# A change to a kernel

A Trainium2 kernel in Tile. Each change is traced through the code before it is run; then its result is given, and at the end why.

## The inputs

From the reference program:

~~~python
kernel_name = 'mk_macaron_d1_jaxref_r4_5a853a'
_drawn_inputs = setup_inputs
def setup_inputs(seed: int=0):
    np.random.seed(seed)
    _w = jnp.asarray
    def _L0_attn_setup():
        import jax, jax.numpy as jnp
        import numpy as np
        B, S, D, H = (2, 512, 256, 16)
        HD = D // H
        key = jax.random.key(seed)
        ks = jax.random.split(key, 5)
        return {'x': jax.random.normal(ks[0], (B, S, D), dtype=jnp.float32), 'qkv_w': jax.random.normal(ks[1], (3 * D, D), dtype=jnp.float32) * (1.0 / np.sqrt(D)), 'qkv_b': jax.random.normal(ks[2], (3 * D,), dtype=jnp.float32) * 0.02, 'proj_w': jax.random.normal(ks[3], (D, D), dtype=jnp.float32) * (1.0 / np.sqrt(D)), 'proj_b': jax.random.normal(ks[4], (D,), dtype=jnp.float32) * 0.02}
    _L0_attn_in = _L0_attn_setup()
    def _L0_ffn_setup():
        import jax, jax.numpy as jnp
        import numpy as np
        TOP_K = 4
        CAP_FACTOR = 4
        def swiglu(x, w1, w2, w3):
            return jax.nn.silu(x @ w1) * (x @ w3) @ w2
        key = jax.random.key(seed)
        ks = jax.random.split(key, 8)
        B, S, D, H, E = (2, 512, 256, 128, 32)
        Hs = 2 * H
        sd = lambda *sh: 1.0 / np.sqrt(sh[-2])
        x = jax.random.normal(ks[0], (B, S, D), dtype=jnp.float32)
        Wg = jax.random.normal(ks[1], (D, E), dtype=jnp.float32) * (1.0 / np.sqrt(D))
        W1 = jax.random.normal(ks[2], (E, D, H), dtype=jnp.float32) * (1.0 / np.sqrt(D))
        W3 = jax.random.normal(ks[3], (E, D, H), dtype=jnp.float32) * (1.0 / np.sqrt(D))
        W2 = jax.random.normal(ks[4], (E, H, D), dtype=jnp.float32) * (1.0 / np.sqrt(H))
        Ws1 = jax.random.normal(ks[5], (D, Hs), dtype=jnp.float32) * (1.0 / np.sqrt(D))
        Ws3 = jax.random.normal(ks[6], (D, Hs), dtype=jnp.float32) * (1.0 / np.sqrt(D))
        Ws2 = jax.random.normal(ks[7], (Hs, D), dtype=jnp.float32) * (1.0 / np.sqrt(Hs))
        return {'x': x, 'Wg': Wg, 'W1': W1, 'W2': W2, 'W3': W3, 'Ws1': Ws1, 'Ws2': Ws2, 'Ws3': Ws3}
    _L0_ffn_in = _L0_ffn_setup()
    _d = {'L0_attn_x': _L0_attn_in['x'], 'L0_attn_qkv_w': _L0_attn_in['qkv_w'], 'L0_attn_qkv_b': _L0_attn_in['qkv_b'], 'L0_attn_proj_w': _L0_attn_in['proj_w'], 'L0_attn_proj_b': _L0_attn_in['proj_b'], 'L0_ffn_Wg': _L0_ffn_in['Wg'], 'L0_ffn_W1': _L0_ffn_in['W1'], 'L0_ffn_W2': _L0_ffn_in['W2'], 'L0_ffn_W3': _L0_ffn_in['W3'], 'L0_ffn_Ws1': _L0_ffn_in['Ws1'], 'L0_ffn_Ws2': _L0_ffn_in['Ws2'], 'L0_ffn_Ws3': _L0_ffn_in['Ws3']}
    _x0 = _d['L0_attn_x']
    _d['L0_attn_x'] = jax.random.normal(jax.random.fold_in(jax.random.key(seed), 1), (1, 4096, 256), dtype=_x0.dtype)
    del _x0
    return _d
def setup_inputs(seed=0):
    import zlib
    import numpy as np
    out = dict(_drawn_inputs(seed))
    spreads = {}
    factors = {'L0_attn_proj_b': 3.162}
    for name, (base, spread) in spreads.items():
        noise = np.random.default_rng([zlib.crc32(name.encode()), seed]).standard_normal(out[name].shape)
        drawn = base * np.exp(spread * noise) if base else spread * noise
        out[name] = jnp.asarray(drawn.astype(out[name].dtype))
    for name, factor in factors.items():
        out[name] = (out[name] * factor).astype(out[name].dtype)
    return out
~~~

## The kernel

This version passes the check below. Parts that the changes do not touch are left out, as marked.

~~~python
from contextlib import ExitStack
import concourse.bass as bass
import concourse.tile as tile
from concourse import mybir
from concourse._compat import with_exitstack
from concourse.bass_isa import ReduceOp
from concourse.masks import make_identity, make_upper_triangular
F32 = mybir.dt.float32
I32 = mybir.dt.int32
U32 = mybir.dt.uint32
AF = mybir.ActivationFunctionType
ALU = mybir.AluOpType
AX = mybir.AxisListType
PSUM = bass.MemoryType.PSUM
DRAM = bass.MemoryType.DRAM
P = 128
T = 4096
D = 256
NT = T // P
NC = D // P
EPS = 1e-5
NH = 16
HD = 16
HP = 32
NG = NH * HP // P
HG = NH // NG
HV = HD + 1
QB = 512
QT = QB // P
NQB = T // QB
SCALE = 0.25
SAFE = 60.0
E = 32
K = 4
H = 128
HS = 256
CAP = 4 * T * K // E
S0 = 512
LOW = 256
BO = 128
NOV = 24
NOVMAX = 112
NSLOT = E * S0 + NOVMAX * BO
CLEARED = E * S0 + NOV * BO
LATER = (3, 4, 5, 6)
PIECES = 24
RW = D + 2 * K
KR = K + 1
BIG = float(1 << 20)
ORDERED = {getattr(mybir.EngineType, n) for n in ("PE", "Activation", "DVE", "SP")}
@with_exitstack
def kernel_body(
    ctx: ExitStack,
    tc: tile.TileContext,
    x: bass.AP,
    wqkv: bass.AP,
    bqk: bass.AP,
    bv: bass.AP,
    wproj: bass.AP,
    bproj: bass.AP,
    wg: bass.AP,
    wexp: bass.AP,
    ws13: bass.AP,
    ws2: bass.AP,
    out: bass.AP,
):
    nc = tc.nc
    const = ctx.enter_context(tc.tile_pool(name="const", bufs=1))
    dram = ctx.enter_context(tc.tile_pool(name="dram", bufs=1, space=DRAM))
    x_in = x.rearrange("b (t p) d -> p (b t) d", p=P)
    x_out = out.rearrange("b (t p) d -> p (b t) d", p=P)
    xgs = [dram.tile([NSLOT + P, RW], F32, name=f"xg{i}") for i in range(2)]
    ys = dram.tile([NSLOT + T * KR, D], F32, name="ys")
    by_token = ys[NSLOT:, :].rearrange("(t p k) d -> p t k d", p=P, k=KR)
    x1 = dram.tile([T, D], F32, name="x1")
    x1_at = x1[:].rearrange("(t p) d -> p t d", p=P)
    xTd = dram.tile([len(LATER), P, NC * QB], F32, name="xTd")
    qd = dram.tile([NQB, NG // 2, 2 * HG, HV, QB], F32, name="qd")
    ident = const.tile([P, P], F32, name="ident")
    make_identity(nc, ident[:])
    before = const.tile([P, P], F32, name="before")
    make_upper_triangular(nc, before[:], val=1.0, diag=False)
    ones = const.tile([P, P], F32, name="ones")
    nc.gpsimd.memset(ones[:], 1.0)
    def iota(name, shape, pattern, base, step):
        t = const.tile(shape, F32, name=name)
        nc.gpsimd.iota(
            t[:], pattern, base=base, channel_multiplier=step, allow_small_or_imprecise_dtypes=True
        )
        return t
# ... lines 91 to 95 left out
    first = const.tile([P, E], F32, name="first")
    nc.vector.tensor_scalar(first[:], iota_e[:], float(S0), None, ALU.mult)
    zeros = const.tile([P, RW], F32, name="zeros")
    nc.vector.memset(zeros[:], 0.0)
    wg_sb = const.tile([P, NC, E], F32, name="wg_sb")
    nc.scalar.dma_start(wg_sb[:], wg.rearrange("(c p) e -> p c e", p=P))
    ws13_sb = const.tile([P, NC, 2 * HS], F32, name="ws13_sb")
    nc.scalar.dma_start(ws13_sb[:], ws13.rearrange("(c p) h -> p c h", p=P))
    ws2_sb = const.tile([P, HS // P, D], F32, name="ws2_sb")
    nc.scalar.dma_start(ws2_sb[:], ws2.rearrange("(c p) d -> p c d", p=P))
    wproj_sb = const.tile([P, NG // 2, D], F32, name="wproj_sb")
# ... lines 107 to 113 left out
    bqk_sb = const.tile([P, 2 * NG], F32, name="bqk_sb")
    nc.scalar.dma_start(bqk_sb[:], bqk)
    def normalize(pool, xt, xn, n, on_act=False):
        mv = pool.tile([P, n, 2], F32, tag="mv", name="mv")
        for i in range(n):
            st = pool.tile([P, 6], F32, tag="st", name="st")
            nc.vector.bn_stats(st[:], xt[:, i, :])
            nc.vector.bn_aggr(mv[:, i, :], st[:])
        ve = pool.tile([P, n], F32, tag="ve", name="ve")
        nc.vector.tensor_scalar(ve[:], mv[:, :, 1], EPS, None, ALU.add)
        r = pool.tile([P, n], F32, tag="r", name="r")
        r2 = pool.tile([P, n], F32, tag="r2", name="r2")
        nc.vector.tensor_scalar(
            r2[:].bitcast(I32), ve[:].bitcast(I32), 1, None, ALU.arith_shift_right
        )
        nc.vector.tensor_scalar(
            r[:].bitcast(I32), r2[:].bitcast(I32), -1.0, float(0x5F3759DF), ALU.mult, ALU.add
        )
        for _ in range(3):
            nc.vector.scalar_tensor_tensor(r2[:], r[:], -0.5, r[:], ALU.mult, ALU.mult)
            nc.vector.tensor_mul(r2[:], r2[:], ve[:])
            nc.vector.scalar_tensor_tensor(r[:], r2[:], 1.5, r[:], ALU.add, ALU.mult)
        yield
        if on_act:
            nc.vector.scalar_tensor_tensor(r2[:], mv[:, :, 0], -1.0, r[:], ALU.mult, ALU.mult)
        for i in range(n):
            if on_act:
                nc.scalar.activation(
                    xn[i], xt[:, i, :], AF.Identity, bias=r2[:, i : i + 1], scale=r[:, i : i + 1]
                )
            else:
                nc.vector.tensor_scalar(
                    xn[i], xt[:, i, :], mv[:, i, 0:1], r[:, i : i + 1], ALU.subtract, ALU.mult
                )
    def turned(pm, xn, n, xT, copy):
        for c in range(NC):
            for i0 in range(0, n, QT):
                tp = pm.tile([P, QB], F32, tag="m", name="tp")
                for i in range(QT):
                    nc.tensor.transpose(
                        tp[:, i * P : (i + 1) * P], xn[i0 + i][:, c * P : (c + 1) * P], ident[:]
                    )
                copy(xT[:, c, i0 * P : (i0 + QT) * P], tp[:])
                yield
    class Layer:
        def __init__(self, index, keep, n, copy):
            self.index, self.n, self.copy = index, n, copy
            self.xg = xgs[index]
            self.nch = NT // n
            self.wk = keep.tile([P, NT, K], F32, name=f"wk{index}")
            self.sidx = keep.tile([P, NT, K], I32, name=f"sidx{index}")
            for name, m in (("count", E), ("held", E), ("total", 1), ("shift", E)):
                t = keep.tile([P, m], F32, name=f"{name}{index}")
                nc.vector.memset(t[:], 0.0)
                setattr(self, name, t)
            self.given = keep.tile([P, 3, self.nch, E], F32, name=f"given{index}")
        def route(self, ch, xt, pool, pm):
            n, t0 = self.n, ch * self.n
            count, held, total, shift = self.count, self.held, self.total, self.shift
            chunk = slice(t0, t0 + n)
            shape = [P, n, E]
            def tile(shape, name, dtype=F32, bufs=1):
                return pool.tile(shape, dtype, tag=name, name=name, bufs=bufs)
            def over_e(a):
                return a.unsqueeze(2).to_broadcast(shape)
            def over_t(a):
                return a.unsqueeze(1).to_broadcast(shape)
            xr = tile([P, n, RW], "xr", bufs=3 if self.index == 0 else 2)
            xT = tile([P, NC, n * P], "xT", bufs=self.nch if self.index == 0 else 1)
            self.xT = xT
            rows = [xr[:, i, 0:D] for i in range(n)]
            yield from normalize(pool, xt, rows, n, on_act=self.index == 0)
            yield
            yield from turned(pm, rows, n, xT, self.copy)
            lg = pm.tile([P, n, E], F32, tag="m", name="lg")
            for t in range(n):
# ... lines 190 to 201 left out
            nc.scalar.activation(sc[:], sc[:], AF.Exp)
            yield
            den = tile([P, n], "den_e")
            nc.vector.tensor_reduce(den[:], sc[:], AX.X, ALU.add)
            nc.vector.reciprocal(den[:], den[:])
            nc.vector.tensor_tensor(sc[:], sc[:], over_e(den[:]), ALU.mult)
            top = tile([P, n, 8], "top")
            idx = tile([P, n, 8], "idx", U32)
            for t in range(n):
                nc.vector.max(top[:, t, :], sc[:, t, :])
                nc.vector.max_index(idx[:, t, :], top[:, t, :], sc[:, t, :])
            nc.vector.tensor_scalar(
                xr[:, :, D + K :], iota_y[:, :n, :], float(t0 * P * KR), None, ALU.add
            )
            idxf = xr[:, :, D : D + K]
            nc.vector.tensor_copy(idxf, idx[:, :, 0:K])
            yield
            hot = [tile(shape, f"hot{k}") for k in range(K)]
            mask = tile(shape, "mask")
# ... lines 221 to 226 left out
            nc.vector.tensor_add(mask[:], mask[:], hot[3][:])
            yield
            pos_ps = pm.tile([P, 2, n, E], F32, tag="m", name="pos_ps")
            for i, lhs in ((0, ones), (1, before)):
# ... lines 231 to 243 left out
            nc.vector.tensor_add(pos[:], cum[:, 0:n, :], pos_ps[:, 1])
            yield
            need = tile([P, E], "need")
            nc.vector.tensor_scalar(need[:], count[:], float(BO - 1 - S0), 0.0, ALU.add, ALU.max)
            needi = tile([P, E], "needi", I32)
            nc.vector.tensor_copy(needi[:], need[:])
            nc.vector.tensor_scalar(
# ... lines 251 to 270 left out
            over = tile(shape, "over")
            nc.vector.tensor_scalar(over[:], pos[:], float(CAP), BIG, ALU.is_ge, ALU.mult)
            nc.vector.tensor_tensor(over[:], over[:], over_t(first[:]), ALU.add)
            step = tile(shape, "step")
            nc.vector.scalar_tensor_tensor(
                step[:], pos[:], float(S0), over_t(behind[:]), ALU.is_ge, ALU.mult
            )
            nc.vector.tensor_add(over[:], over[:], step[:])
            nc.vector.tensor_tensor(step[:], pos[:], over_t(full[:]), ALU.is_ge)
            nc.vector.tensor_tensor(step[:], step[:], over_t(anew[:]), ALU.mult)
            nc.vector.tensor_add(over[:], over[:], step[:])
            nc.vector.tensor_add(pos[:], pos[:], over[:])
            nc.vector.tensor_scalar(full[:], number, 0.0, None, ALU.is_gt)
            nc.vector.tensor_mul(full[:], full[:], anew[:])
            nc.vector.tensor_add(shift[:], shift[:], full[:])
            nc.vector.tensor_copy(held[:], need[:])
            yield
            slot = tile([P, n, K], "slot")
            for k in range(K):
                nc.vector.tensor_mul(hot[k][:], hot[k][:], pos[:])
                nc.vector.tensor_reduce(slot[:, :, k], hot[k][:], AX.X, ALU.add)
            beyond = tile([P, n, K], "beyond")
            nc.vector.tensor_scalar(beyond[:], slot[:], BIG, -BIG, ALU.is_ge, ALU.mult)
            nc.vector.tensor_add(self.sidx[:, chunk, :], slot[:], beyond[:])
            nc.vector.tensor_scalar(beyond[:], slot[:], BIG, 0.5, ALU.is_lt, ALU.mult)
            nc.vector.tensor_mul(self.wk[:, chunk, :], top[:, :, 0:K], beyond[:])
            group = f"scatter{self.index}"
            for t in range(n):
                for k in range(K):
                    ins = nc.gpsimd.indirect_dma_start(
                        out=self.xg[:],
                        out_offset=bass.IndirectOffsetOnAxis(
                            ap=self.sidx[:, t0 + t, k : k + 1], axis=0
                        ),
                        in_=xr[:, t, :],
                        in_offset=None,
                    ).ins
                    tc.declare_no_dep(ins, group=group, reason="rows of their own")
                    tc.add_to_no_dep_group(group, ins)
            yield
        def shared(self, ch, xt, xT, pool, pm):
            nh = HS // P
            for i0 in range(0, self.n, QT):
                hT = pool.tile([P, nh, QB], F32, tag="shT", name="shT")
                for hc in range(nh):
                    u = pool.tile([P, QB], F32, tag="u", name="u")
                    for j in range(2):
                        ps = pm.tile([P, QB], F32, tag="m", name="sh_ps")
                        h0 = j * HS + hc * P
                        for c in range(NC):
                            nc.tensor.matmul(
                                ps[:],
                                ws13_sb[:, c, h0 : h0 + P],
                                xT[:, c, i0 * P : (i0 + QT) * P],
                                start=(c == 0),
                                stop=(c == NC - 1),
                            )
                        if j == 0:
                            th = pool.tile([P, QB], F32, tag="th", name="th")
                            nc.scalar.activation(th[:], ps[:], AF.Tanh, scale=0.5)
                            nc.vector.scalar_tensor_tensor(
                                u[:], th[:], 1.0, ps[:], ALU.add, ALU.mult
                            )
                        else:
                            nc.vector.tensor_mul(hT[:, hc, :], u[:], ps[:])
                        yield
                for i in range(0, QT, 2):
                    o = pm.tile([P, 2, D], F32, tag="m", name="so")
                    for j in range(2):
                        for hc in range(nh):
                            nc.tensor.matmul(
                                o[:, j, :],
                                hT[:, hc, (i + j) * P : (i + j + 1) * P],
                                ws2_sb[:, hc, :],
                                start=(hc == 0),
                                stop=(hc == nh - 1),
                            )
                    t = i0 + i
                    nc.vector.scalar_tensor_tensor(
                        xt[:, t : t + 2, :], o[:], 0.25, xt[:, t : t + 2, :], ALU.mult, ALU.add
                    )
                    yield
            t0 = ch * self.n
            nc.sync.dma_start(by_token[:, t0 : t0 + self.n, K, :], xt[:])
        def shared_half(self, xt, xT, t0, pool, pm, bufs=3):
            nh = HS // P
            made = []
            for hc in range(nh):
                pair = []
                for j in range(2):
                    ps = pm.tile([P, QB], F32, tag="m", name="sh_ps")
# ... lines 362 to 371 left out
                th = pool.tile([P, QB], F32, tag="th", name="th", bufs=2 * bufs - 2)
                nc.scalar.activation(th[:], pair[0][:], AF.Tanh, scale=0.5)
                made.append((th, *pair))
            yield
            hT = pool.tile([P, nh, QB], F32, tag="shT", name="shT", bufs=bufs)
            for hc, (th, h1, h3) in enumerate(made):
                u = pool.tile([P, QB], F32, tag="u", name="u")
                nc.vector.scalar_tensor_tensor(u[:], th[:], 1.0, h1[:], ALU.add, ALU.mult)
                nc.vector.tensor_mul(hT[:, hc, :], u[:], h3[:])
            yield
            for i in range(0, QT, 2):
                o = pm.tile([P, 2, D], F32, tag="m", name="so")
# ... lines 384 to 393 left out
                nc.vector.scalar_tensor_tensor(part, o[:], 0.25, part, ALU.mult, ALU.add)
            nc.sync.dma_start(by_token[:, t0 : t0 + QT, K, :], xt)
            yield
        def low(self, pool):
            least = pool.tile([P, 1], F32, name="least", bufs=1)
            nc.vector.tensor_reduce(least[:], self.count[:], AX.X, ALU.min)
            flag = pool.tile([P, 1], I32, name="low", bufs=1)
            nc.vector.tensor_scalar(flag[:], least[:], float(LOW), None, ALU.is_lt)
            return flag
        def clear_low(self, pool):
            n = LOW // P
            shape = [P, E, n]
            at = pool.tile(shape, F32, name="at", bufs=1)
            nc.gpsimd.iota(
                at[:],
                [[0, E], [P, n]],
                base=0,
# ... lines 411 to 413 left out
            row = pool.tile(shape, F32, name="low_row", bufs=1)
# ... lines 415 to 421 left out
            count = self.count[:].unsqueeze(2).to_broadcast(shape)
            nc.vector.tensor_tensor(at[:], at[:], count, ALU.is_lt)
            nc.vector.tensor_scalar(at[:], at[:], float(NSLOT), None, ALU.mult)
            nc.vector.tensor_add(row[:], row[:], at[:])
            away = pool.tile([P, 1], F32, name="low_away", bufs=1)
            nc.vector.tensor_scalar(away[:], iota_p[:], float(NSLOT), None, ALU.add)
            rowi = pool.tile([P, E * n], I32, name="low_rowi", bufs=1)
# ... lines 429 to 431 left out
            for i in range(E * n):
                nc.gpsimd.indirect_dma_start(
                    out=self.xg[:],
                    out_offset=bass.IndirectOffsetOnAxis(ap=rowi[:, i : i + 1], axis=0),
                    in_=zeros[:],
                    in_offset=None,
                )
        def experts(self, low=None):
            if low is not None:
                few = nc.values_load(low[0:1, 0:1], min_val=0, max_val=1)
                with tc.If(few > 0), tc.tile_pool(name="low", bufs=1) as pool:
                    self.clear_low(pool)
            with (
                tc.tile_pool(name=f"expert{self.index}", bufs=3, reuse_waits="tile") as pool,
                tc.tile_pool(name=f"ps_t{self.index}", bufs=2, space=PSUM) as ps_t,
                tc.tile_pool(name=f"ps_h{self.index}", bufs=4, space=PSUM) as ps_h,
                tc.tile_pool(name=f"ps_o{self.index}", bufs=2, space=PSUM) as ps_o,
# ... lines 449 to 462 left out
        def share_out(self, pool, pm, scratch):
            def tile(n, name, dtype=F32, pool=pool):
                name = f"{name}_{self.index}"
                return pool.tile([P, n], dtype, tag=name, name=name, bufs=1)
            self.wrow = tile(NOVMAX, "wrow", I32)
            self.eb = tile(NOVMAX, "eb")
            self.more = tile(1, "more", I32)
            nc.vector.tensor_scalar(self.more[:], self.total[:], float(NOV), None, ALU.is_gt)
            whole = tile(1, "whole", I32, scratch)
            nc.vector.tensor_copy(whole[:], iota_p[:])
            nc.vector.tensor_scalar(
# ... lines 474 to 482 left out
            for h in range(self.nch // nch):
                columns = tile(3, f"columns{h}")
                for i in range(3):
                    tp = pm.tile([P, P], F32, tag="m", name="given_ps")
# ... lines 487 to 493 left out
                nc.vector.tensor_scalar(member[:], iota_b[:], columns[:, 0:1], None, ALU.is_ge)
                nc.vector.tensor_scalar(inside[:], iota_b[:], end[:], None, ALU.is_lt)
                nc.vector.tensor_mul(member[:], member[:], inside[:])
                halves.append((member, columns))
            ps = pm.tile([P, NOVMAX], F32, tag="m", name="eb_ps")
# ... lines 499 to 511 left out
        def clear_rest(self, pool, ps_t, halves):
            nch = P // E
            taken = pool.tile([P, nch, E], F32, tag="taken", name="taken", bufs=1)
# ... lines 515 to 521 left out
            tp = ps_t.tile([P, P], F32, tag="tp", name="taken_ps")
            nc.tensor.transpose(tp[:], taken[:].rearrange("p c e -> p (c e)"), ident[:])
            ps = ps_t.tile([P, NOVMAX], F32, tag="tp", name="limit_ps")
            for h, (member, columns) in enumerate(halves):
                limit = pool.tile([P, 1], F32, tag="limit", name="limit", bufs=1)
# ... lines 527 to 534 left out
            full = pool.tile([P, NOVMAX], F32, tag="full", name="full", bufs=1)
            nc.vector.tensor_scalar(full[:], iota_b[:], float(BO), iota_p[:], ALU.mult, ALU.add)
            row = pool.tile([P, NOVMAX], F32, tag="row", name="row", bufs=1)
            nc.vector.tensor_scalar(row[:], full[:], float(E * S0), None, ALU.add)
            nc.vector.tensor_tensor(full[:], full[:], ps[:], ALU.is_lt)
            nc.vector.tensor_scalar(full[:], full[:], float(NSLOT), None, ALU.mult)
            nc.vector.tensor_add(row[:], row[:], full[:])
            away = pool.tile([P, 1], F32, tag="away", name="away", bufs=1)
            nc.vector.tensor_scalar(away[:], iota_p[:], float(NSLOT), None, ALU.add)
            rowi = pool.tile([P, NOVMAX], I32, tag="rowi", name="rowi", bufs=1)
            nc.vector.tensor_scalar(rowi[:], row[:], away[:], None, ALU.min)
            for b in range(NOV, NOVMAX):
                nc.gpsimd.indirect_dma_start(
                    out=self.xg[:],
                    out_offset=bass.IndirectOffsetOnAxis(ap=rowi[:, b : b + 1], axis=0),
                    in_=zeros[:],
                    in_offset=None,
# ... lines 552 to 554 left out
            def weights(i):
                if i < len(blocks):
                    made.append(self.load_weights(*blocks[i], pool))
            def rows(i):
                if i < len(blocks):
                    made[i].update(self.load_rows(*blocks[i], pool))
# ... lines 561 to 574 left out
        def load_weights(self, kind, i, pool):
            tag = "w" if kind == "expert" else "wb"
            w = pool.tile([P, 2 * NC * H + D], F32, tag=tag, name=tag, bufs=4)
            if kind == "expert":
                nc.sync.dma_start(w[:], wexp[i * P : (i + 1) * P, :])
            else:
                nc.gpsimd.indirect_dma_start(
                    out=w[:],
                    out_offset=None,
                    in_=wexp,
                    in_offset=bass.IndirectOffsetOnAxis(ap=self.wrow[:, i : i + 1], axis=0),
                )
            return {"w": w}
        def load_rows(self, kind, i, pool):
            if kind == "expert":
                n, r, e = S0 // P, i * S0, float(i)
            else:
                n, r, e = 1, E * S0 + i * BO, self.eb[:, i : i + 1]
            tag = "xb" if n > 1 else "xbb"
            xb = pool.tile([P, n, RW], F32, tag=tag, name=tag)
            parts = n if kind == "expert" and i == 0 else 1
            rows = self.xg[r : r + n * P, :].rearrange("(p i) d -> p i d", p=P)
            for a in range(0, n, n // parts):
# ... lines 598 to 600 left out
        def turn(self, b, pool, ps_t):
            n, xb = b["n"], b["xb"]
            xT = pool.tile([P, NC, S0], F32, tag="xT", name="xT", bufs=2)
            for c in range(NC):
                tp = ps_t.tile([P, S0], F32, tag="tp", name="xbt_ps")
# ... lines 606 to 609 left out
                if c % 2:
                    nc.vector.tensor_copy(xT[:, c, : n * P], tp[:, : n * P])
                else:
                    nc.scalar.copy(xT[:, c, : n * P], tp[:, : n * P])
            pair = pool.tile([P, S0 // P, K], F32, tag="pair", name="pair")
# ... lines 615 to 617 left out
            to = pool.tile([P, S0 // P], F32, tag="to", name="to")
            nc.vector.tensor_reduce(to[:, :n], pair[:, :n], AX.X, ALU.add)
            toi = pool.tile([P, S0 // P], I32, tag="toi", name="toi", bufs=12)
            slot = iota_s[:] if n > 1 else iota_p[:]
            nc.vector.scalar_tensor_tensor(
                toi[:, :n], slot, float(b["r"]), to[:, :n], ALU.add, ALU.max
            )
            b["xT"], b["toi"] = xT, toi
        def first_half(self, b, pool, ps_h):
            w, xT, n = b["w"], b["xT"], b["n"]
            h = []
            for j in range(2):
                ps = ps_h.tile([P, S0], F32, tag="h", name="h")
# ... lines 631 to 639 left out
            s1 = pool.tile([P, S0], F32, tag="s1", name="s1", bufs=2)
            nc.scalar.activation(s1[:, : n * P], h[0][:, : n * P], AF.Silu)
            hT = pool.tile([P, S0], F32, tag="hT", name="hT", bufs=2)
            nc.vector.tensor_mul(hT[:, : n * P], s1[:, : n * P], h[1][:, : n * P])
            b["hT"] = hT
        def second_half(self, b, pool, ps_o):
            w2, hT, n = b["w"][:, 2 * NC * H :], b["hT"], b["n"]
            yb = pool.tile([P, S0 // P, D], F32, tag="yb", name="yb", bufs=6)
            group = f"send{self.index}"
            for i0 in range(0, n, 2):
                m = min(2, n - i0)
                o = ps_o.tile([P, 2, D], F32, tag="o", name="o")
# ... lines 652 to 655 left out
                if i0 % 4:
                    nc.scalar.copy(yb[:, i0 : i0 + m, :], o[:, :m, :])
                else:
                    nc.vector.tensor_copy(yb[:, i0 : i0 + m, :], o[:, :m, :])
            for i in range(n):
                ins = nc.gpsimd.indirect_dma_start(
                    out=ys[:],
                    out_offset=bass.IndirectOffsetOnAxis(ap=b["toi"][:, i : i + 1], axis=0),
                    in_=yb[:, i, :],
                    in_offset=None,
# ... lines 666 to 668 left out
        def finished(self, pool, t, xt):
            y = pool.tile([P, KR, D], F32, tag="y", name="y")
            nc.sync.dma_start(y[:], by_token[:, t, :, :])
            self.add_up(y, t, xt)
        def add_up(self, y, t, xt):
            for k in range(K):
                nc.vector.scalar_tensor_tensor(
                    xt,
                    y[:, k, :],
                    self.wk[:, t, k : k + 1],
                    y[:, K, :] if k == 0 else xt,
                    ALU.mult,
                    ALU.add,
                )
    def first_front(layer, keep):
        n = layer.n
        with (
            tc.tile_pool(name="front", bufs=2) as pool,
            tc.tile_pool(name="ps_f", bufs=8, space=PSUM) as pm,
            tc.manual_schedule(engines=ORDERED),
        ):
            rows = 8
            zero = pool.tile([P, rows * RW], F32, name="zero", bufs=1)
            nc.vector.memset(zero[:], 0.0)
            nch = layer.nch
            xts = [
                pool.tile([P, n, D], F32, tag="x", name="xt", bufs=nch) for _ in range(nch)
            ]
            def load(ch, m):
                for i in range(0, n, m):
                    t = ch * n + i
                    nc.sync.dma_start(xts[ch][:, i : i + m, :], x_in[:, t : t + m, :])
# ... lines 701 to 716 left out
            )
            routes = [layer.route(ch, xts[ch], pool, pm) for ch in range(nch)]
            xTs = []
            def go_on(ch, pieces):
                for _ in range(pieces):
                    next(routes[ch])
            turns = NC * n // QT
            def norm(ch):
                go_on(ch, 2)
                xTs.append(layer.xT)
            def halves():
                for h in range(NT // QT):
                    ch, i = divmod(h, n // QT)
                    yield layer.shared_half(
                        xts[ch][:, i * QT : (i + 1) * QT, :],
                        xTs[ch][:, :, i * QB : (i + 1) * QB],
                        h * QT,
                        pool,
                        pm,
                    )
            half = halves()
            late = []
            def finish():
                while late:
                    next(late.pop(0))
            norm(0)
            go_on(0, turns)
            norm(1)
            for ch in range(nch):
# ... lines 746 to 749 left out
                go_on(ch, 2)
                one, two = (next(half), next(half)) if ch > 0 else (iter(()), iter(()))
                next(one, None)
                go_on(ch, 3)
                next(one, None)
                next(two, None)
                if ch + 2 < nch:
                    norm(ch + 2)
                next(one, None)
                next(two, None)
                if ch > 0:
                    late.append(two)
            flag = layer.low(keep)
            layer.share_out(keep, pm, pool)
            for it in half:
                next(it)
                next(it)
                finish()
                late.append(it)
            finish()
        return flag
    def projections(layer, side):
        keep, kT, v = side
        norm = keep.tile([P, 2, NQB], F32, name="norm")
        sums = keep.tile([P, NC, NQB], F32, name="sums")
        with (
            tc.tile_pool(name="proj", bufs=2, reuse_waits="tile") as pool,
            tc.tile_pool(name="ps_p", bufs=8, space=PSUM) as pm,
            tc.manual_schedule(engines=ORDERED),
        ):
            wqk_sb = pool.tile([P, NC, 2, NG // 2, P], F32, name="wqk_sb", bufs=1)
# ... lines 781 to 791 left out
            bias_sb = pool.tile([P, 2, NG // 2], F32, name="bias_sb", bufs=1)
            swapped = pool.tile([P, 2 * NG], F32, name="swapped", bufs=1)
# ... lines 794 to 799 left out
            high_half = pool.tile([P, 1], F32, name="high_half", bufs=1)
# ... lines 801 to 805 left out
            one_row = pool.tile([P, 1], F32, name="one_row", bufs=1)
            nc.vector.tensor_scalar(one_row[:], behind[:], SCALE, None, ALU.mult)
            wv_sb = pool.tile([P, NC, NH, HD], F32, name="wv_sb", bufs=1)
# ... lines 809 to 815 left out
            bv_sb = pool.tile([1, NH, HD], F32, name="bv_sb", bufs=1)
            nc.scalar.dma_start(bv_sb[:], bv.rearrange("o (h r) -> o h r", r=HP)[:, :, :HD])
            bproj_sb = pool.tile([P, D], F32, name="bproj_sb", bufs=1)
            nc.scalar.dma_start(bproj_sb[:], bproj.to_broadcast([P, D]))
            nc.vector.memset(v[:, :, :, HD : HD + 1], 1.0)
            def fetch(t):
                y = pool.tile([P, KR, D], F32, tag="y", name="y", bufs=6)
                nc.sync.dma_start(y[:], by_token[:, t, :, :])
                return y
            ys_of = {}
            def begin(c):
                xt = pool.tile([P, QT, D], F32, tag="x", name="xt")
# ... lines 828 to 831 left out
                xn = pool.tile([P, QT, D], F32, tag="xn", name="xn")
                rows = [xn[:, i, :] for i in range(QT)]
                for _ in normalize(pool, xt, rows, QT):
                    pass
                nc.gpsimd.tensor_tensor(
                    xt[:], xt[:], bproj_sb[:].unsqueeze(1).to_broadcast([P, QT, D]), ALU.add
# ... lines 838 to 840 left out
            def queries_or_keys(c, i, xT):
# ... lines 842 to 850 left out
                part = pool.tile([P, NG // 2, QB], F32, tag="q", name="q", bufs=3)
                for h in range(NG // 2):
                    ps = pm.tile([P, QB], F32, tag="m", name="qk_ps")
# ... lines 854 to 865 left out
                    sq = pool.tile([P, QB], F32, tag="sq", name="sq", bufs=NG)
# ... lines 867 to 876 left out
            def norms(c, i, squares):
                ps = pm.tile([P, QB], F32, tag="m", name="sq_ps")
                for h in range(NG // 2):
                    nc.tensor.matmul(
                        ps[h * 2 * HP : (h + 1) * 2 * HP, :],
                        of_half,
                        squares[h][:],
                        start=True,
                        stop=True,
                    )
                nc.vector.tensor_reduce(norm[:, i, c : c + 1], ps[:], AX.X, ALU.max)
            def values(c, xT):
                for t in range(0, QT, 2):
                    ps = pm.tile([P, 2, D], F32, tag="m", name="v_ps")
                    for a in range(2):
# ... lines 892 to 898 left out
                        for cc in range(NC):
# ... lines 900 to 905 left out
                            )
                    t0 = c * QT + t
                    nc.scalar.copy(
                        v[:, t0 : t0 + 2, :, 0:HD],
                        ps[:].rearrange("p a (h r) -> p a h r", r=HD),
                    )
# ... lines 912 to 914 left out
            for c in range(NQB):
                xT = pool.tile([P, NC, QB], F32, tag="xT", name="xT")
                sums_of = iter([sums[:, cc, c : c + 1] for cc in range(NC)])
                for _ in turned(
# ... lines 919 to 922 left out
                    lambda out, ps: nc.scalar.activation(
                        out, ps, AF.Identity, accum_out=next(sums_of)
                    ),
                ):
                    pass
                q2 = queries_or_keys(c, 0, xT)
                if c + 1 < NQB:
# ... lines 930 to 935 left out
            most = small.tile([P, 3], F32, name="most")
            nc.vector.tensor_reduce(most[:, 0:2], norm[:], AX.X, ALU.max)
            mean_in = small.tile([P, NC], F32, name="mean_in")
            nc.vector.tensor_reduce(mean_in[:], sums[:], AX.X, ALU.add)
            nc.vector.tensor_scalar(mean_in[:], mean_in[:], 1.0 / T, None, ALU.mult)
            ps = pm.tile([P, NG // 2], F32, tag="m", name="kmean_ps")
# ... lines 942 to 950 left out
            mean = small.tile([P, NG // 2], F32, name="mean")
            nc.vector.tensor_add(mean[:], ps[:], bias_sb[:, 1, :])
            nc.vector.tensor_mul(mean[:], mean[:], mean[:])
            ps = pm.tile([P, 1], F32, tag="m", name="mean_ps")
# ... lines 955 to 963 left out
            bound = small.tile([P, 2], F32, name="bound")
# ... lines 965 to 968 left out
            top = small.tile([P, 2], F32, name="top")
            nc.gpsimd.partition_all_reduce(top[:], bound[:], P, ReduceOp.max)
            shift = small.tile([P, 1], F32, name="shift")
            nc.vector.tensor_scalar(shift[:], top[:, 0:1], -1.0, SAFE, ALU.mult, ALU.add)
            nc.vector.tensor_scalar(shift[:], shift[:], 0.0, -4 * SAFE, ALU.min, ALU.max)
            low = small.tile([P, 1], F32, name="low")
            nc.vector.tensor_sub(low[:], shift[:], top[:, 1:2])
            within = small.tile([P, 1], F32, name="within")
            nc.vector.tensor_scalar(within[:], low[:], -SAFE, None, ALU.is_ge)
            flag = small.tile([P, 1], I32, name="flag")
# ... lines 979 to 982 left out
    def read_queries(q, b, g):
        for j in range(HG):
            nc.sync.dma_start(q[j * HP : j * HP + HV, :], qd[b, g // 2, 2 * j + g % 2])
    def take_maxima(kT):
        with (
            tc.tile_pool(name="maxima", bufs=2, reuse_waits="tile") as pool,
            tc.tile_pool(name="ps_x", bufs=3, space=PSUM) as ps_x,
        ):
            for b in range(NQB):
                for g in range(NG):
                    q = pool.tile([P, QB], F32, tag="q", name="q")
                    nc.vector.memset(q[:], 0.0)
                    read_queries(q, b, g)
                    most = pool.tile([P, QB], F32, tag="most", name="most")
                    for t in range(QT):
                        neg = pool.tile([P, P], F32, tag="neg", name="neg")
                        nc.gpsimd.memset(neg[:], 0.0)
                        for j in range(HG):
                            rows = slice(j * HP, (j + 1) * HP)
                            part = pool.tile([P, NQB // 2], F32, tag="part", name="part")
                            for i in range(NQB // 2):
                                ps = ps_x.tile([P, 2, QB], F32, tag="s", name="max_ps")
# ... lines 1005 to 1020 left out
                        tp = ps_x.tile([P, P], F32, tag="m", name="neg_ps", bufs=1)
# ... lines 1022 to 1029 left out
    class Banks:
        RING = 6
        def __init__(self, pool):
            self.all = pool.tile([P, self.RING + 2, QB], F32, name="banks")
            self.next = 0
            self.turn = 0
            self.over = False
            self.lent = 0
        def acc(self):
            return self.all[:, self.RING + self.turn, :]
        def other(self):
            return self.RING + 1 - self.turn
        def tile(self, shape, dtype, tag, name):
            self.lent = 1
            if self.over:
                self.next = (self.next + 1) % (self.RING + 2)
            bank = self.all[:, self.next if self.over else self.other(), :]
            n = 1
            for m in shape[1:]:
                n *= m
            names = "abcd"[: len(shape) - 1]
            sizes = dict(zip(names, shape[1:]))
            return bank[:, :n].rearrange(f"p ({' '.join(names)}) -> p {' '.join(names)}", **sizes)
        def scores(self):
            n = HG
            banks, runs = [], []
            if not self.lent:
                banks.append(self.other())
                runs.append([0])
                n -= 1
            self.lent = max(0, self.lent - 1)
            ring = [(self.next + i) % self.RING for i in range(n)]
            self.next = (self.next + n) % self.RING
            for i, k in enumerate(ring):
                banks.append(k)
                if i >= 2 and len(runs[-1]) == 1 and k == ring[i - 1] + 1:
                    runs[-1].append(len(banks) - 1)
                else:
                    runs.append([len(banks) - 1])
            return banks, runs
    def attention(layer, kT, v, shift, keep):
# ... lines 1071 to 1073 left out
        with (
            tc.tile_pool(name="attend", bufs=2, reuse_waits="tile") as pool,
            tc.tile_pool(name="ps_a", bufs=1, space=PSUM) as ps_a,
            tc.manual_schedule(engines=ORDERED),
        ):
            pm = Banks(ps_a)
            nc.vector.memset(pm.all[:, Banks.RING :, :], 0.0)
            q_tiles = [pool.tile([P, QB], F32, name=f"q{i}", bufs=1) for i in range(3)]
            for q in q_tiles:
                nc.vector.memset(q[:], 0.0)
            def load_queries(b, g):
                q = q_tiles[(b * NG + g) % 3]
                read_queries(q, b, g)
                qs[b, g] = q
            def shift_queries(b, g):
                q = qs[b, g]
                nc.vector.tensor_scalar(q[:], q[:], shift[:], None, ALU.add)
            def load_x(b):
                xs[b] = pool.tile([P, QT, D], F32, tag="x", name="xq")
                nc.sync.dma_start(xs[b][:], x1_at[:, b * QT : (b + 1) * QT, :])
            def scores(b, g, t):
                banks, runs = pm.scores()
                q = qs[b, g]
                for j in range(HG):
                    rows = slice(j * HP, (j + 1) * HP)
                    nc.tensor.matmul(
                        pm.all[:, banks[j], :],
                        kT[rows, g, t * P : (t + 1) * P],
                        q[rows, :],
                        start=True,
                        stop=True,
                    )
                ex = pool.tile([P, HG, QB], F32, tag="ex", name="ex", bufs=3)
                for run in runs:
                    i, k, n = run[0], banks[run[0]], len(run)
                    nc.scalar.activation(
                        ex[:, i : i + n, :], pm.all[:, k : k + n, :], AF.Exp, scale=SCALE
                    )
                return ex
# ... lines 1113 to 1128 left out
            def divide(n, b, g, acc):
                o = pool.tile([P, QB], F32, tag="o", name="o")
                nc.vector.tensor_copy(o[:], acc)
                den = pool.tile([P, QB], F32, tag="den", name="den", bufs=1)
                nc.vector.stream_shuffle(den[:], o[:], [HD] * HP)
                nc.vector.reciprocal(den[:], den[:])
                if g % 2 == 0:
                    both = pool.tile([P, QB], F32, tag="both", name="both", bufs=3)
# ... lines 1137 to 1139 left out
                    )
                else:
                    both = outs[b, g // 2]
                    nc.vector.scalar_tensor_tensor(
# ... lines 1144 to 1146 left out
                    nc.vector.tensor_add(both[:], both[:], den[:])
                if g == NG - 1 and b < NQB - 1:
                    for i in range(0, QT, 2):
                        at(n + 5 + i, lambda i=i: project_out(b, i))
                    free = [
                        m
                        for m in range(n + 9, n + 1 + NG * NT)
                        if 3 <= (m - n - 1) % NT <= 24 and (m - n - 1) % 3 == 0
                    ]
                    for m, f in zip(free, front(b)):
                        at(m, f)
            def at(n, f):
                later.setdefault(n, []).append(f)
            def front(b):
                made = {}
                def piece():
                    if "it" not in made:
                        made["it"] = both()
                    next(made["it"], None)
                def both():
                    xt = xs[b]
                    yield from layer.route(b, xt, pool, pm)
                    if b not in LATER:
                        yield from layer.shared(b, xt, layer.xT, pool, pm)
                    elif b < NQB - 2:
                        nc.sync.dma_start(x1_at[:, b * QT : (b + 1) * QT, :], xt[:])
                        nc.sync.dma_start(
                            xTd[b - LATER[0]], layer.xT[:].rearrange("p c q -> p (c q)")
                        )
                return [piece] * PIECES
            def project_out(b, i):
                pr = pm.tile([P, 2, D], F32, tag="m", name="pr_ps")
# ... lines 1179 to 1185 left out
                            stop=(h == NG // 2 - 1),
                        )
                part = xs[b][:, i : i + 2, :]
                nc.vector.tensor_add(part, part, pr[:])
            load_queries(0, 0)
            shift_queries(0, 0)
            load_x(0)
            for i in range(CLEARED // P):
                at(
                    i + 1,
                    lambda i=i: nc.sync.dma_start(
                        xgs[1][i * P : (i + 1) * P, :], zeros[:]
                    ),
                )
            at(0, lambda: nc.vector.memset(zeros[:], 0.0))
            for n, (b, g, t) in enumerate(steps):
                if t == 0 and n + NT < len(steps):
                    nb, ng, _ = steps[n + NT]
                    at(n + 2, lambda nb=nb, ng=ng: load_queries(nb, ng))
                    at(n + 11, lambda nb=nb, ng=ng: shift_queries(nb, ng))
                    if ng == 0:
                        at(n + 2, lambda nb=nb: load_x(nb))
            ahead = 2
            parts = {n: scores(*steps[n]) for n in range(ahead)}
            for n, step in enumerate(steps):
                if n + ahead < len(steps):
                    parts[n + ahead] = scores(*steps[n + ahead])
                values(n, *step, parts.pop(n))
            for n in sorted(later):
                for f in later[n]:
                    f()
            pm.over = True
            last = NQB - 1
            layer.copy = nc.scalar.copy
            halves = {}
            def half(b, xt, xT):
                halves[b] = layer.shared_half(xt, xT, b * QT, pool, pm, bufs=2)
            half(last - 1, xs[last - 1][:], layer.xT)
            for b in LATER[:-1]:
                both = pool.tile([P, HG, QB], F32, tag="ex", name="ex", bufs=3)
                n = NC * QB
# ... lines 1227 to 1229 left out
                nc.sync.dma_start(x_of, x1_at[:, b * QT : (b + 1) * QT, :])
                half(b, x_of, flat[:, :n].rearrange("p (c q) -> p c q", c=NC))
            def go_on(b, pieces=1):
                for _ in range(pieces):
                    next(halves[b])
            go_on(last - 1, 2)
            for i in range(0, QT, 2):
                project_out(last, i)
            route = layer.route(last, xs[last], pool, pm)
            next(route)
            next(route)
            go_on(last - 1)
            go_on(LATER[0])
            for _ in range(NC + 1):
                next(route)
            go_on(LATER[0])
            go_on(LATER[1])
            for _ in range(3):
                next(route)
            go_on(LATER[0])
            for _ in range(2):
                next(route)
            half(last, xs[last][:], layer.xT)
            rest = [*LATER[1:-1], last]
            go_on(rest[0])
            layer.share_out(keep, pm, pool)
            for b, after in zip(rest, rest[1:]):
                go_on(after, 2)
                go_on(b)
            go_on(rest[-1])
    of_head = const.tile([P, HG, HP // HG], F32, name="of_head")
    nc.gpsimd.memset(of_head[:], 1.0)
    for base, step, sign in ((0, -HP, 1), (HD - 1, HP, -1)):
        nc.gpsimd.affine_select(
            of_head[:],
            of_head[:],
            pattern=[[step, HG], [0, HP // HG]],
            compare_op=ALU.is_ge,
            fill=0.0,
            base=base,
            channel_multiplier=sign,
        )
    of_both = const.tile([P, 2, HG, HP // HG], F32, name="of_both")
# ... lines 1273 to 1284 left out
    rows = const.tile([P, HG], F32, name="rows")
# ... lines 1286 to 1295 left out
    behind = const.tile([P, 1], F32, name="behind")
    nc.vector.tensor_reduce(behind[:], rows[:], AX.X, ALU.add)
    low_half = const.tile([P, 1], F32, name="low_half")
    nc.vector.tensor_reduce(low_half[:], of_head[:, :, 0], AX.X, ALU.add)
    with tc.tile_pool(name="keep0", bufs=1) as keep:
# ... lines 1301 to 1303 left out
        side = ctx.enter_context(tc.tile_pool(name="side", bufs=1, side="right"))
        with tc.tile_pool(name="kv", bufs=1, side="right", reuse_waits="tile") as kv:
            kT = kv.tile([P, NG, T], F32, name="kT")
            v = kv.tile([P, NT, NH, HV], F32, name="v")
# ... lines 1308 to 1314 left out
    with (
        tc.tile_pool(name="last", bufs=6, reuse_waits="tile") as pool,
        tc.manual_schedule(engines=ORDERED),
    ):
        ready = []
        for t in range(NT):
            xt = pool.tile([P, D], F32, tag="x", name="xt")
# ... lines 1322 to 1327 left out
_OUTS = [((1, T, D), "float32")]
def _laid_out(np, i):
# ... lines 1330 to 1336 left out
    def by_partition(a):
        return a.reshape(E, NC, P, H).transpose(0, 2, 1, 3).reshape(E, P, NC * H)
    return {
# ... lines 1340 to 1346 left out
        "wexp": np.concatenate(
            [by_partition(i["L0_ffn_W1"]), by_partition(i["L0_ffn_W3"]), i["L0_ffn_W2"]], axis=2
        ).reshape(E * P, 2 * NC * H + D),
        "ws13": np.concatenate([i["L0_ffn_Ws1"], i["L0_ffn_Ws3"]], axis=1),
        "ws2": i["L0_ffn_Ws2"],
    }
def kernel(**inputs):
# ... lines 1354 to 1361 left out
    for name, a in laid_out.items():
        a = _np.ascontiguousarray(a)
        arrays[f"in_{name}_dram"] = a
        args.append(
            nc.dram_tensor(
                f"in_{name}_dram", a.shape, _mybir.dt.from_np(a.dtype), kind="ExternalInput"
            ).ap()
        )
    for i, (shape, dtype) in enumerate(_OUTS):
        dt = _mybir.dt.from_np(_np.dtype(dtype))
        args.append(nc.dram_tensor(f"out_{i}_dram", shape, dt, kind="ExternalOutput").ap())
# ... lines 1373 to 1378 left out
~~~

## The check

Each version is built for the chip and then run in the instruction-level simulator with its race detector on. The run must end, and the outputs must be finite and agree with the reference within bounds. A version can fail by a data race, a semaphore race, a deadlock, NaN or inf, wrong values, a read of memory that it has not written, or a refusal by the build. The simulator fills memory that was never written with NaN and refuses most reads of bytes that still belong to an earlier tile. Tile gives a tile its slot at its first write; tiles of one tag take their slots in the order in which the code first writes them, while other ready work may be reordered; a deadlock over slots is found when the kernel is built.

## Change 1, to the kernel above

~~~diff
--- before.py
+++ after.py
@@ -43,7 +43,7 @@
 NSLOT = E * S0 + NOVMAX * BO
 CLEARED = E * S0 + NOV * BO
 LATER = (3, 4, 5, 6)
-PIECES = 24
+PIECES = 28
 RW = D + 2 * K
 KR = K + 1
 BIG = float(1 << 20)
@@ -291,11 +291,17 @@
                 nc.vector.tensor_reduce(slot[:, :, k], hot[k][:], AX.X, ALU.add)
             beyond = tile([P, n, K], "beyond")
             nc.vector.tensor_scalar(beyond[:], slot[:], BIG, -BIG, ALU.is_ge, ALU.mult)
-            nc.vector.tensor_add(self.sidx[:, chunk, :], slot[:], beyond[:])
-            nc.vector.tensor_scalar(beyond[:], slot[:], BIG, 0.5, ALU.is_lt, ALU.mult)
-            nc.vector.tensor_mul(self.wk[:, chunk, :], top[:, :, 0:K], beyond[:])
+            kept = tile([P, n, K], "kept")
+            nc.vector.tensor_scalar(kept[:], slot[:], BIG, 0.5, ALU.is_lt, ALU.mult)
+            nc.vector.tensor_mul(self.wk[:, chunk, :], top[:, :, 0:K], kept[:])
+            if self.index == 0:
+                nc.vector.tensor_add(self.sidx[:, chunk, :], slot[:], beyond[:])
+            else:
+                nc.vector.tensor_add(slot[:], slot[:], beyond[:])
             group = f"scatter{self.index}"
             for t in range(n):
+                if self.index > 0:
+                    nc.vector.tensor_copy(self.sidx[:, t0 + t, :], slot[:, t, :])
                 for k in range(K):
                     ins = nc.gpsimd.indirect_dma_start(
                         out=self.xg[:],
@@ -307,6 +313,8 @@
                     ).ins
                     tc.declare_no_dep(ins, group=group, reason="rows of their own")
                     tc.add_to_no_dep_group(group, ins)
+                if self.index > 0:
+                    yield
             yield
         def shared(self, ch, xt, xT, pool, pm):
             nh = HS // P
@@ -1247,8 +1255,8 @@
             for _ in range(3):
                 next(route)
             go_on(LATER[0])
-            for _ in range(2):
-                next(route)
+            for _ in route:
+                pass
             half(last, xs[last][:], layer.xT)
             rest = [*LATER[1:-1], last]
             go_on(rest[0])
~~~

### Trace

1. The diff, hunk by hunk.
 - `PIECES = 24` becomes 28: the length of the list that `front(b)` returns, zipped against `free`.
 - `route`: a new tile `kept` ([P, n, K] F32, tag "kept", bufs 1). `wk` is computed from `kept` rather than from a second write of `beyond`. For index 0, `sidx[:, chunk, :]` is written as before. For index 1, `slot` is updated in place and each `sidx[:, t0 + t, :]` is copied inside the scatter loop.
 - `route`: for index 1, a `yield` after each t's four scatters.
 - The tail of `attention`: two `next(route)` calls become a drain, `for _ in route: pass`.

2. The values. `beyond` is -BIG where slot >= BIG. Previously `sidx = slot + beyond` went straight to I32. For index 1 it is now `slot = slot + beyond` in F32, then a `tensor_copy` from F32 to I32. Slots are integers below 2^24: NSLOT is 16384 + 14336 = 30720, and BIG plus slot is near 2^20. The conversion therefore meets whole numbers. `kept` reads `slot` before the in-place add in the code's order, all on VectorE, so `wk` gets the old test against BIG. Does the in-place add misplace data? Input and output are the same addresses element for element, with no offset overlap. Closed by that.

3. The new tile and the operands. `kept` holds n·K·4 bytes per partition, 64 bytes at n = 4, before padding. That growth is small. It is written whole by `tensor_scalar` before `tensor_mul` reads it. The copy `sidx[:, t0 + t, :]` from `slot[:, t, :]` is SBUF to SBUF, [P, 4] on both sides. The scatter reads `sidx[:, t0 + t, k : k + 1]`, written just above it in the same trip. Closed by `nc.vector.tensor_copy(self.sidx[:, t0 + t, :], slot[:, t, :])`.

4. How many yields does a layer-1 route have? The printed ones are: `normalize` 1; the bare yield 2; `turned` with NC = 2 and n = QT = 4 gives 3 and 4; after Exp 5; after `idxf` 6; after `mask` 7; after `tensor_add(pos...)` 8; after `held` 9; the last 10. Parts of `route` are left out. The passing tail drove this same generator with 2 + (NC + 1) + 3 + 2 = 10 calls of `next`, and the scatters follow the ninth printed yield. One hidden yield would have left them unissued, so 10 is the full count. With four new yields the count is 14.

5. The tail drain. Before it, 2 + 3 + 3 = 8 calls have run. The drain then runs from yield 8 through 14 to the end. All scatters of t = 0..3 are issued before `half(last, ...)`, and no StopIteration escapes a for loop. Closed by `for _ in route:`.

6. Are there enough places for the pieces? With d = m - n - 1 in 8..127, a multiple of 3, and d % 32 in 3..24:
 - first 32: 9, 12, 15, 18, 21, 24, which is 6;
 - second: 36, 39, 42, 45, 48, 51, 54, which is 7;
 - third: 69, 72, 75, 78, 81, 84, 87, which is 7;
 - fourth: 99, 102, 105, 108, 111, 114, 117, 120, which is 8.
 That is 28, equal to the new PIECES, so the zip drops nothing.

7. How many pieces are needed for b = 0, 1, 2 (not in LATER)? `shared` is printed whole: hc 2 times j 2 gives 4 yields, and the o loop `range(0, QT, 2)` gives 2, so 6. Its closing `nc.sync.dma_start(by_token[:, t0 : t0 + self.n, K, :], xt[:])` comes after the last yield. Before the change: 10 + 6 = 16 yields, so the DMA was in piece 17. After it: 14 + 6 = 20 yields, so the DMA is in piece 21. All work is emitted, but later in the order.

8. Where do those pieces fall? Piece 17 was the 4th of the third group, d = 78. Piece 20 is the last of the third group, d = 87. Piece 21 is the first of the fourth group, d = 99. `divide` for g = NG - 1 needs the finished accumulator, so its n is no earlier than step b·128 + 127. Then m = n + 1 + d is at offset d, or later, in block b + 1. `values`, which calls it, is left out; a larger n would only move the piece later.

9. What else touches `xs[b]`'s slot in block b + 1? `xs[b] = pool.tile([P, QT, D], F32, tag="x", name="xq")` comes from pool "attend" with bufs=2. Load times follow `if t == 0 and n + NT < len(steps)` with `nb, ng, _ = steps[n + NT]`, and `if ng == 0: at(n + 2, ... load_x(nb))`. For ng == 0 the step n is at offset 96 of block nb - 1, so the load is at offset 98. The uses run:
 - `load_x(0)` before the loop, first slot;
 - `load_x(1)` at step 98, second slot;
 - `load_x(2)` at step 128 + 98 = 226, which needs the slot of `xs[0]`.

10. Is `xs[0]` finished by step 226? In the passing version its last access was the `by_token` DMA at step 128 + 78 = 206, before 226. Now piece 20 at step 215 does the last `scalar_tensor_tensor` into `xt`, and piece 21 is at step 227 at the earliest. Its `by_token` store reads `xs[0]` one step after `load_x(2)` has been emitted.

11. Can the load move behind the store? Both are `nc.sync.dma_start`. The block is under `tc.manual_schedule(engines=ORDERED)`, and ORDERED names "SP", so the SP order stays as written: load into `xs[2]` at 226, store from `xs[0]` at 227. The load is the first write of `xs[2]` and needs one of two slots. `xs[1]` is in use in block 2: its `project_out` adds and front come then. `xs[0]` is released only after all its accessors, the store among them. The store sits behind the load on SP. The load waits for the store's release, and the store waits for its turn behind the load: a cycle.

12. Does `reuse_waits="tile"` or another "x" user change that? In `attend` the tiles of `route` and `shared` carry tags such as "xr", "xT", "shT", "u", "th", none of them "x". No third slot appears on the printed lines, and the old tile still has a read to come. Whatever the grain of the waits, that read precedes any legal overwrite.

13. The remaining places. For b = 3, 4, 5 the route's 14 yields put the `x1_at` store in piece 15, the second of the third group, d = 72, before 98. For b = 6 the route ends by then too. In layer 0, `if self.index > 0` keeps the yields at their old number, so `first_front`'s counts hold.

14. Weighing. The arithmetic and the drain are sound. The four added yields move the last read of `xs[0]` from step 206 to step 227, past the allocation of `xs[2]` at 226 in a two-slot tag, with both DMAs on an ordered queue. This does not depend on timing and is met when slots are assigned. The forecast is a slot deadlock found at build.

Verdict before the run: it deadlocks (chance of passing: 5 in 100).

### Result

The version deadlocked.

~~~text
DeadlockException: Deadlock detected!
Tile xq_22675 (needed by I-22676, InstDMACopy from kernel.py::1101) is waiting for a slot of tag 'x' of pool 'attend' (bufs=2); all of that tag's slots are held by xq_19426, xq_20788.
If the tiles on a line above must be live at the same time, raise bufs= for their tag or give some of them another tag.
  line 1381, in kernel: with _tile.TileContext(nc) as tc:
~~~

## Trying a fix

Step 11 found it: xq_22675 is the `xs[2]` load, and xq_19426 and xq_20788 are `xs[0]` and `xs[1]`, the two slots of tag 'x'. The yield after the last scatter group makes an empty piece before `route`'s closing `yield`, costing the decisive place.

~~~diff
--- before.py
+++ after.py
@@ -314,5 +314,5 @@
                     tc.declare_no_dep(ins, group=group, reason="rows of their own")
                     tc.add_to_no_dep_group(group, ins)
-                if self.index > 0:
+                if self.index > 0 and t < n - 1:
                     yield
             yield
~~~

The route now has 13 yields and `shared` 6, so the `by_token` store is in piece 20, at d = 87. That is step 215 for block 0, ahead of `load_x(2)` at 226, and later blocks keep the same offsets. Each token's scatters still have a piece of their own. No memory is added. The tail's drain follows any count. The remaining risk is bank or ordering trouble in left-out lines, which seems small. Chance of passing: 88 in 100.

The patched version passed the check.

The run confirms that 19 yields before the `by_token` store avoid the deadlock in the check; the patched version was not run on a chip. The patch cures the fault and gives up only an empty piece. In "Each token's scatters", a `t` covers 128 tokens, and the first group shares its piece with the slot arithmetic. Step 215 rests on the left-out `values`. A third `xq` buffer, which the message proposes, would be another remedy if SBUF has room; it was not tried.

## Why change 1 failed

The rule comes from the message and the written order: with two slots in a tag and the second tile still to be used behind that load, the oldest tile's last access has to stand before the load that first writes the third tile, when both are DMAs on a queue that `manual_schedule(engines=ORDERED)` keeps in order. Before the change, the store came 20 steps before that load by the trace's count, so the same two slots sufficed.

On a chip. The build stops while the instructions are being ordered, so no program exists and nothing reaches a chip.

The trace in hindsight. The forecast was right. Steps 7 to 11 decided it, and the recount of 28 places agrees with them.

Step 8 rested on the left-out `values` for the step of `divide`, and step 12 on the printed part of `route` for the users of tag "x". The message settles the second: both holders are `xq` tiles and `bufs=2`. Step 4 inferred from the old ten `next` calls that no yield is hidden; the results fit that count but do not print it.

The patched version drops one yield of four and passes, which fits the boundary that step 8 drew between pieces 20 and 21.

To carry over. When yields are added to a generator whose pieces are spread over fixed steps, recompute the step of each tile's last access and compare it with the step that loads the next tile to need its slot, especially when both are DMAs on one queue kept in written order.
